# A change to a kernel

A Trainium2 kernel in Tile for eight cores. Each change is traced through the code before it is run; then its result is given, and at the end why.

## The inputs

From the reference program:

~~~python
kernel_name = 'mk_prb_d1_jaxref_r4_5e4d83'
~~~

The reference program's inputs, by name, type and shape, before any split over the cores:

~~~text
L0_attn_x: bfloat16 [2, 1024, 512]
L0_attn_Wq: bfloat16 [512, 512]
L0_attn_Wk: bfloat16 [512, 512]
L0_attn_Wv: bfloat16 [512, 512]
L0_attn_Wg: bfloat16 [512, 512]
L0_attn_Wo: bfloat16 [512, 512]
L0_attn_gamma: bfloat16 [512]
L0_attn_beta: bfloat16 [512]
L0_ffn_up_kernel: bfloat16 [512, 2048]
L0_ffn_up_bias: bfloat16 [2048]
L0_ffn_down_kernel: bfloat16 [2048, 512]
L0_ffn_down_bias: bfloat16 [512]
~~~

## The kernel

This version passes the check below. Parts that the changes do not touch are left out, as marked.

~~~python
from contextlib import ExitStack
import concourse.bass as bass
import concourse.tile as tile
from concourse import mybir
from concourse.libnrt import PhysicalAddress, get_dma_mask_from_physical, logical_to_physical_core_id
BF = mybir.dt.bfloat16
F32 = mybir.dt.float32
I16 = mybir.dt.int16
A = mybir.AluOpType
ACT = mybir.ActivationFunctionType
X = mybir.AxisListType.X
D = 512
# ... lines 13 to 24 left out
def kernel(tc: tile.TileContext, ins: dict, outs: list) -> None:
    nc = tc.nc
    x = ins["L0_attn_x"]
    out = outs[0]
    V, S, P, T = nc.vector, nc.scalar, nc.gpsimd, nc.tensor
    with (
        tc.sbuf_pool(name="sb", bufs=1) as sb,
        tc.psum_pool(name="pm", bufs=2) as pm,
        tc.psum_pool(name="pt", bufs=2) as pt,
# ... lines 34 to 47 stand in the diff
            up_n = mk([128, 4, 256], BF, "up_n")
            dn_n = mk([128, 2, 512], BF, "dn_n")
            wn = {nm: mk([128, 512], BF, "wn_" + nm) for nm in ("g", "v", "k", "q")}
            def load_w(nm):
                nc.scalar.dma_start(out=wn[nm][:], in_=ins["L0_attn_W" + nm][:, :])
# ... lines 53 to 65 left out
            nc.sync.dma_start(out=up_n[:], in_=ins["L0_ffn_up_kernel"].rearrange("(k p) f -> p k f", p=128))
            nc.sync.dma_start(out=dn_n[:], in_=ins["L0_ffn_down_kernel"].rearrange("(k p) f -> p k f", p=128))
            xo = mk([128, 2, 512], BF, "xo")
# ... lines 69 to 82 stand in the diff
                            pattern=[[-1, 128]], channel_multiplier=1)
            L = mk([128, 4, 32], BF, "Lmat")
            Lc = mk([128, 4, 32], BF, "Lc")
            P.memset(L[:], 1.0)
            P.affine_select(out=L[:], in_=L[:], compare_op=A.is_ge, fill=0.0, base=0,
                            pattern=[[32, 4], [1, 32]], channel_multiplier=-1)
            P.affine_select(out=L[:], in_=L[:], compare_op=A.is_ge, fill=0.0, base=-16,
                            pattern=[[-32, 4], [0, 32]], channel_multiplier=1)
            P.affine_select(out=L[:], in_=L[:], compare_op=A.is_ge, fill=0.0, base=31,
                            pattern=[[32, 4], [0, 32]], channel_multiplier=-1)
            P.memset(Lc[:], -1.0)
# ... lines 94 to 101 left out
            P.memset(H[:], 1.0)
            P.affine_select(out=H[:], in_=H[:], compare_op=A.is_ge, fill=0.0, base=0,
                            pattern=[[-16, 8]], channel_multiplier=1)
            P.affine_select(out=H[:], in_=H[:], compare_op=A.is_ge, fill=0.0, base=15,
                            pattern=[[16, 8]], channel_multiplier=-1)
            cm = mk([128, 4, 32], I16, "cmask")
            P.memset(cm[:], 1)
            cmask = mk([128, 8, 32], I16, "cmask8")
            for g in range(4):
                P.affine_select(out=cm[32 * g:32 * g + 32, 0, :], in_=cm[32 * g:32 * g + 32, 0, :],
                                compare_op=A.is_ge, fill=0, base=0, pattern=[[1, 32]], channel_multiplier=-1)
# ... lines 113 to 118 stand in the diff
            P.memset(nhalf[:], -0.5)
            dfull = [mk([128, 32, 17], F32, f"dfull{i}") for i in range(2)]
            M = [mk([128, 32, 17], F32, f"M{i}") for i in range(2)]
            Ts = [mk([128, 32, 17], BF, f"T{i}") for i in range(2)]
# ... lines 123 to 125 left out
            def quant(pq, wt, G, tag, E):
                am = mk([128, G, 4], F32, tag + "am")
                g = G // len(pq)
                for k, part in enumerate(pq):
# ... lines 130 to 144 left out
                xs = mk([128, G, 32, 4], BF, tag + "xs")
                E["xs"].tensor_tensor(out=xs[:], in0=wt, in1=over_rows(inv), op=A.mult)
# ... lines 147 to 165 left out
                qf = mk([128, G, 128], BF, tag + "qf")
                E["qf"].tensor_tensor(out=qf[:].rearrange("p g (j b) -> p g j b", j=32), in0=xs[:],
                                in1=over_rows(sc), op=A.mult)
                yield qf
            def steps(g, n):
                for _ in range(n):
                    r = next(g)
                return r
            def evac(eng, out, in_):
                return S.copy(out=out, in_=in_) if eng is S else eng.tensor_copy(out, in_)
# ... lines 176 to 188 left out
            q1 = mk([128, 1024], BF, "q1")
            k1 = mk([128, 1024], BF, "k1")
# ... lines 191 to 200 stand in the diff
                S.activation(out=mean[nm][:], in_=sm[:], func=ACT.Copy, scale=-1.0 / D)
            def shift(E, out, in_, col):
                if E is V:
                    V.tensor_scalar(out=out, in0=in_, scalar1=col, scalar2=None, op0=A.add)
                elif E is S:
                    S.activation(out=out, in_=in_, func=ACT.Identity, bias=col)
                else:
                    P.tensor_tensor(out=out, in0=in_, in1=col.to_broadcast([128, 512]), op=A.add)
            def w_centre(nm, E):
                shift(E, wc[nm][:], wn[nm][:], mean[nm][:])
            def w_transpose(nm):
                p_w = pw.tile([128, 4, 128], BF, name="p_w", tag="w")
                for kt in range(4):
                    T.transpose(p_w[:, kt, :], wc[nm][:, 128 * kt:128 * kt + 128], ident[:])
                psum["w" + nm] = p_w
            def w_evac(nm):
                S.activation(out=wT[:, :, wT_at[nm], :], in_=psum["w" + nm][:], func=ACT.Copy,
                             scale=-1.0 if nm == "g" else 1.0)
# ... lines 219 to 224 left out
            def x_evac(n0, eng):
                evac(eng, xT[:, :, 128 * n0:128 * n0 + 256].rearrange("p k (i t) -> p k i t", i=2), psum["x", n0][:])
            def gram(n0):
                p_gm = pw.tile([128, 2, 129], F32, name="p_gm", tag="w")
                for i in range(2):
                    for kt in range(4):
                        xs = xT[:, kt, 128 * (n0 + i):128 * (n0 + i) + 128]
                        T.matmul(p_gm[:, i, 0:128], lhsT=xs, rhs=xs, start=kt == 0, stop=kt == 3)
                    for kt in range(4):
                        xs = xT[:, kt, 128 * (n0 + i):128 * (n0 + i) + 128]
                        T.matmul(p_gm[:, i, 128:129], lhsT=xs, rhs=onesm[:, 0:1], start=kt == 0, stop=kt == 3)
                psum["gm", n0] = p_gm
            def sums(n0):
                p_gm = pw.tile([128, 2, 129], F32, name="p_gm", tag="w")
                for i in range(2):
                    for kt in range(4):
                        xs = xT[:, kt, 128 * (n0 + i):128 * (n0 + i) + 128]
                        T.matmul(p_gm[:, i, 128:129], lhsT=xs, rhs=onesm[:, 0:1], start=kt == 0, stop=kt == 3)
                psum["gm", n0] = p_gm
            def sums_read(n0):
# ... lines 245 to 251 stand in the diff
                    n = n0 + i
                    dj = mk([128, 128], F32, f"dj{n}")
                    V.scalar_tensor_tensor(out=dj[:], in0=psum["gm", n0][:, i, 0:128], scalar=1.0 / D, in1=ident[:],
                                           op0=A.mult, op1=A.mult, accum_out=ss[:, n:n + 1])
# ... lines 256 to 259 left out
            def rstd_a(hf):
                n4 = slice(4 * hf, 4 * hf + 4)
                V.scalar_tensor_tensor(out=m2[:, n4], in0=sx[:, n4], scalar=1.0 / (D * D), in1=sx[:, n4], op0=A.mult, op1=A.mult)
                V.scalar_tensor_tensor(out=ss[:, n4], in0=ss[:, n4], scalar=EPS, in1=m2[:, n4], op0=A.add, op1=A.subtract)
            def rstd_b(hf):
                n4 = slice(4 * hf, 4 * hf + 4)
                S.activation(out=lv[hf][:], in_=ss[:, n4], func=ACT.Ln)
                S.activation(out=rs[:, n4], in_=lv[hf][:], func=ACT.Exp, scale=-0.5)
            def rstd_c(hf):
                n4 = slice(4 * hf, 4 * hf + 4)
                V.scalar_tensor_tensor(out=rs2[:, n4], in0=rs[:, n4], scalar=32.0 ** -0.5, in1=rs[:, n4], op0=A.mult, op1=A.mult)
            def vg(n0):
# ... lines 272 to 278 left out
            def ez_read(n0):
                for n in (n0, n0 + 1):
                    S.activation(out=ez[:, n, :], in_=psum["vg", n0][:, n - n0, 128:256], func=ACT.Exp, scale=rs[:, n:n + 1])
            def vt_read(n0, E=V):
# ... lines 283 to 286 left out
                    V.tensor_scalar(out=vt[:, n, :], in0=psum["vg", n0][:, n - n0, 0:128], scalar1=rs2[:, n:n + 1],
                                    scalar2=None, op0=A.mult)
            def gate_clamp(hf):
                _, n4 = halves(hf)
                V.tensor_scalar(out=ez[:, n4, :], in0=ez[:, n4, :], scalar1=1e18, scalar2=None, op0=A.min)
            def gate(hf):
                _, n4 = halves(hf)
                S.activation(out=gt[:, n4, :], in_=ez[:, n4, :], func=ACT.Ln, bias=1.0)
            def decay(hf):
# ... lines 296 to 304 left out
            def en_read(hf):
                S.activation(out=en[:, halves(hf)[0]], in_=psum["b", hf][:], func=ACT.Exp, scale=1.0)
            def ep_read(hf):
                S.activation(out=ep[:, halves(hf)[0]], in_=psum["b", hf][:], func=ACT.Exp, scale=-1.0)
            def half_sums(hf):
                V.tensor_copy(hs[:, 32 * hf:32 * hf + 32], psum["h", hf][:].rearrange("p a b -> p (a b)"))
            ds = [mk([128, 16], F32, f"ds{hf}") for hf in range(2)]
            dd = [mk([128, 16], F32, f"dd{hf}") for hf in range(2)]
            def decay_sum(hf):
# ... lines 314 to 320 left out
            def decay_exp(hf):
                S.activation(out=dd[hf][:], in_=ds[hf][:], func=ACT.Exp, scale=-1.0)
            def decay_full(hf):
                P.tensor_copy(dfull[hf][:, :, 0:16], dd[hf][:].unsqueeze(1).to_broadcast([128, 32, 16]))
            def qk(nm, hf):
# ... lines 326 to 331 left out
            def qk_read(nm, hf):
                sl, _ = halves(hf)
                dst, e = (k1, en) if nm == "k" else (q1, ep)
                V.scalar_tensor_tensor(out=dst[:, sl], in0=e[:, sl], scalar=1e30, in1=psum[nm, hf][:],
                                       op0=A.min, op1=A.mult)
            def k_transpose(hf):
                p_kt = pt.tile([128, 4, 128], BF, name="p_kt", tag="tr")
                for i in range(4):
                    n = 4 * hf + i
                    T.transpose(p_kt[:, i, :], k1[:, 128 * n:128 * n + 128], ident[:])
                psum["kt", hf] = p_kt
            def k_evac(hf, E=S):
                evac(E, kt_[:, halves(hf)[1], :], psum["kt", hf][:])
            mvo = mk([128, 2, 2], F32, "mvo")
# ... lines 346 to 358 stand in the diff
                P.tensor_tensor(out=rso[:], in0=veo[:], in1=nhalf[:], op=A.pow)
            xn = [mk([128, 4, 32, 4], BF, f"xn{t}") for t in range(2)]
            def own_norm(t):
                V.tensor_scalar(out=xn[t][:], in0=xo[:, t, :].rearrange("p (k b j) -> p k j b", j=32, b=4),
                                scalar1=mvo[:, 0, t:t + 1], scalar2=rso[:, t:t + 1], op0=A.subtract, op1=A.mult)
            def own_transpose(t):
                p_x = pt.tile([128, 4, 128], BF, name="p_xn", tag="tr")
                for i in range(4):
                    T.transpose(p_x[:, i, :], xn[t][:, i].rearrange("p a b -> p (a b)"), ident[:])
                psum["xn", t] = p_x
            def own_evac(t, eng):
                evac(eng, xnT[:, :, 128 * t:128 * t + 128], psum["xn", t][:])
            ub = mk([128, 16], F32, "ub")
            ubp = mk([8, 2, 32, 4], BF, "ubp")
# ... lines 373 to 444 stand in the diff
            wt_dn = mk([128, 8, 32, 4], BF, "wt_dn")
            dn_src, qd = [], []
            def dn_transpose():
                p_dn = pq.tile([128, 8, 128], BF, name="p_dn", tag="q")
                dn_src.append(p_dn[:].rearrange("p g (b j) -> p g b j", j=32))
                for dq in range(4):
# ... lines 451 to 457 stand in the diff
                           in_=dn_src[0][:, 4 * ch:4 * ch + 4])
            def dn_back(ch):
                pb = pt.tile([128, 2, 256], BF, name="pb_dn", tag="tr")
                for fh in range(2):
                    for dq in range(2):
                        T.transpose(pb[:, fh, 128 * dq:128 * dq + 128], d_qf[ch][:, 2 * dq + fh, :], ident[:])
                psum["pd", ch] = pb
            def dn_pack(ch, E=S):
                evac(E, dnq[ch][:], psum["pd", ch][:].rearrange("p a b -> p (a b)"))
            def dn_send(ch):
                inc = cc.remote_dma_broadcast_einops(wdn[:, ch], dnq[ch][:], remote_sem=cc.sems[1 + ch],
                                                     repeat="R p c -> S p R c")
                cc.wait_inc(cc.sems[1 + ch], inc, acquire=[wdn[:, ch]])
            res = mk([128, 2, 512], BF, "res")
# ... lines 472 to 502 stand in the diff
                        yield c, c // 4, c % 4, slice(32 * (c % 4), 32 * (c % 4) + 32), slice(32 * h, 32 * h + 32), h
            def after(ins, done):
                tc.add_manual_dep(ins.ins, done.ins.name, mybir.DependencyInfo(
                    mybir.DependencyClass.Sync, mybir.DependencyReason.DATA),
                    reason="row tiles of one bank in turn")
            def scores(hf, done=()):
                done = list(done)
                for c, n, s, sp, hp, h in chunks(hf):
                    cs = slice(32 * c, 32 * c + 32)
                    m = T.matmul(GL[sp, h, 0, n, :], lhsT=k1[hp, cs], rhs=q1[hp, cs], start=True, stop=True)
# ... lines 513 to 518 left out
            def states_read(hf, E=S):
# ... lines 520 to 548 left out
            def inter(hf, marked):
                for c, n, s, sp, hp, h in chunks(hf):
                    if c == 0:
                        continue
                    st = Ts[0][hp, :, c - 1] if hf == 0 else Ts[1][hp, :, c - 16]
                    m = T.matmul(GL[hp, s, 0, n, :], lhsT=st, rhs=q1[hp, 32 * c:32 * c + 32], start=False,
# ... lines 555 to 558 left out
            def y_read(i, E):
                evac(E, y[i][:].rearrange("p n s t -> p s n t"), GL[:, 2 * i:2 * i + 2, 0, :])
            def y_send():
                inc_y = 0
# ... lines 563 to 570 stand in the diff
            ms = mk([128, 2, 2], F32, "ms")
            var = mk([128, 2], F32, "var")
            ry = mk([128, 2], F32, "ry")
            att = mk([128, 2, 512], F32, "att")
            def y_square(E=V):
                if E is S:
                    S.activation(out=ysq[:], in_=yr[:], func=ACT.Square)
                else:
                    E.tensor_tensor(out=ysq[:], in0=yr[:], in1=yr[:], op=A.mult)
            def y_sums():
                p_s = pt.tile([128, 2, 2], F32, name="p_s", tag="tr")
                for t in range(2):
                    for k, src in enumerate((yr, ysq)):
                        for j in range(4):
                            T.matmul(p_s[:, k, t:t + 1], lhsT=src[:, 4 * t + j, :], rhs=onesm[:, 0:1], start=j == 0, stop=j == 3)
                psum["ps"] = p_s
            e2 = mk([128, 2], F32, "e2")
            def y_eps():
                P.tensor_scalar(out=e2[:], in0=veo[:], scalar1=EPS, scalar2=None, op0=A.mult)
            def y_var():
                p_s = psum["ps"]
                V.tensor_copy(ms[:], p_s[:])
                V.scalar_tensor_tensor(out=var[:], in0=ms[:, 0, :], scalar=-1.0 / (D * D), in1=ms[:, 0, :], op0=A.mult, op1=A.mult)
                V.scalar_tensor_tensor(out=var[:], in0=ms[:, 1, :], scalar=1.0 / D, in1=var[:], op0=A.mult, op1=A.add)
# ... lines 595 to 606 stand in the diff
                return c0 % 256, slice(c0, c0 + (128 if z else 256))
            def down(ch, t, z=""):
                if ("d", t) not in psum:
                    psum["d", t] = po.tile([128, 512], F32, name=f"p_d{t}")
                o, cs = part(ch, z)
                for r in range(8):
                    for fh in range(2):
                        w0 = 256 * fh + o
                        T.matmul(psum["d", t][:, cs], lhsT=hT[:, 2 * r + fh, 128 * t:128 * t + 128],
                                 rhs=wdn[:, ch, r, w0:w0 + cs.stop - cs.start], start=r == 0 and fh == 0,
                                 stop=r == 7 and fh == 1)
            def result(ch, t, z=""):
                _, cs = part(ch, z)
                V.tensor_tensor(out=res[:, t, cs], in0=psum["d", t][:, cs], in1=att[:, t, cs], op=A.add)
# ... lines 621 to 623 left out
            ):
                def psum_pools(*names):
                    return [stack.enter_context(tc.psum_pool(name=nm, bufs=n)) for nm, n in names]
                pw, pq = psum_pools(("pw", 2), ("pq", 2))
                p_dummy = pm.tile([128, 512], F32, name="p_dummy", tag="mm")
# ... lines 629 to 868 stand in the diff
                            inc = sum(get_dma_mask_from_physical(logical_to_physical_core_id(first + o), dst.phys).bit_count()
                                      for o in range(1, 8))
                            cc.wait_inc(cc.sems[4 + k], inc, acquire=[gath[:, 1:8, t, cs]])
                            nc.sync.dma_start(out=out[t, 0:128, cs], in_=res[:, t, cs])
                            nc.sync.dma_start(out=out[t, 128:1024, cs].rearrange("(r p) d -> p r d", p=128),
                                              in_=gath[:, 1:8, t, cs])
~~~

## The check

Each version is built for the chip and then run in the instruction-level simulator with its race detector on. The run must end, and the outputs must be finite and agree with the reference within bounds. A version can fail by a data race, a semaphore race, a deadlock, NaN or inf, wrong values, a read of memory that it has not written, or a refusal by the build. The simulator fills memory that was never written with NaN and refuses most reads of bytes that still belong to an earlier tile. Tile gives a tile its slot at its first write; tiles of one tag take their slots in the order in which the code first writes them, while other ready work may be reordered; a deadlock over slots is found when the kernel is built.

## Change 1, to the kernel above

~~~diff
--- before.py
+++ after.py
@@ -34,14 +34,14 @@
     ):
         def mk(shape, dt, name):
             return sb.tile(shape, dt, name=name)
-        wup = mk([128, 8, 1024], BF, "wup")
+        wup = mk([128, 2, 8, 512], BF, "wup")
         wdn = mk([128, 2, 8, 512], BF, "wdn")
         yr = mk([128, 8, 128], BF, "yr")
         gath = mk([128, 8, 2, 512], BF, "gath")
         with tc.collective(
             replica_groups=[list(range(8))],
             shared_outs=[wup[:], wdn[:], yr[:], gath[:]],
-            sems=9,
+            sems=10,
         ) as cc:
             pid = nc.sync.partition_id()
             bidx = nc.sync.snap(pid // 4)
@@ -69,14 +69,14 @@
             nc.sync.dma_start(
                 out=xo[:], in_=x[:, bass.ds(pid * 128, 128), :].rearrange("b p d -> p b d"))
             ubr = mk([8, 256], BF, "ubr")
-            dbb = mk([128, 512], BF, "dbb")
-            gbc = mk([128, 512], BF, "gbc")
-            bbc = mk([128, 512], BF, "bbc")
+            gbr = mk([8, 128], BF, "gbr")
+            dbr = mk([1, 512], BF, "dbr")
             nc.sync.dma_start(out=ubr[:], in_=ins["L0_ffn_up_bias"].rearrange("(r f) -> r f", r=8))
+            nc.sync.dma_start(out=gbr[0:4, :], in_=ins["L0_attn_gamma"].rearrange("(r f) -> r f", r=4))
+            nc.sync.dma_start(out=gbr[4:8, :], in_=ins["L0_attn_beta"].rearrange("(r f) -> r f", r=4))
+            nc.sync.dma_start(out=dbr[:], in_=ins["L0_ffn_down_bias"].rearrange("(o f) -> o f", o=1))
             wo_n = mk([128, 4, 512], BF, "wo_n")
             nc.sync.dma_start(out=wo_n[:], in_=ins["L0_attn_Wo"].rearrange("(k p) f -> p k f", p=128))
-            for row, nm in ((gbc, "L0_attn_gamma"), (bbc, "L0_attn_beta"), (dbb, "L0_ffn_down_bias")):
-                nc.sync.dma_start(out=row[:], in_=ins[nm][:].partition_broadcast(128))
             ident = mk([128, 128], BF, "ident")
             P.memset(ident[:], 0.0)
             P.affine_select(out=ident[:], in_=ident[:], compare_op=A.not_equal, fill=1.0, base=0,
@@ -113,6 +113,9 @@
             V.tensor_copy(cmask[:], cm[:, 0:1, :].to_broadcast([128, 8, 32]))
             onesm = mk([128, 128], BF, "onesm")
             P.memset(onesm[:], 1.0)
+            sel = mk([1, 2], BF, "sel")
+            P.memset(sel[:, 0:1], 0.0)
+            P.memset(sel[:, 1:2], 1.0)
             Asb = mk([128, 4, 8, 32], BF, "Asb")
             V.memset(Asb[:], 0.0)
             nhalf = mk([128, 2], F32, "nhalf")
@@ -191,10 +194,10 @@
             kt_ = mk([128, 8, 128], BF, "k1t")
             hs = mk([128, 64], F32, "hs")
             mean = {}
+            junk = mk([128, 512], BF, "junk")
             psum = {}
             wc = {nm: mk([128, 512], BF, "wc_" + nm) for nm in "gvkq"}
             def w_mean(nm):
-                junk = mk([128, 512], BF, "junk" + nm)
                 sm = mk([128, 1], F32, "wsum" + nm)
                 S.activation(out=junk[:], in_=wn[nm][:], func=ACT.Copy, accum_out=sm[:])
                 mean[nm] = mk([128, 1], F32, "wnm" + nm)
@@ -245,7 +248,6 @@
                 V.tensor_copy(sx[:, n0:n0 + 2], psum["gm", n0][:, :, 128])
             def x_square(n0):
                 for n in (n0, n0 + 1):
-                    junk = mk([128, 512], BF, f"junkx{n}")
                     S.activation(out=junk[:], in_=xb[:, n, :], func=ACT.Square, scale=D ** -0.5, accum_out=ss[:, n:n + 1])
             def gram_read(n0):
                 for i in range(2):
@@ -346,13 +348,19 @@
             rso = mk([128, 2], F32, "rso")
             veo = mk([128, 2], F32, "veo")
             xnT = mk([128, 4, 256], BF, "xnT")
-            so = mk([128, 2, 2], F32, "so")
             def own_sum(i):
                 t, k = i // 2, i % 2
-                junk = mk([128, 512], BF, f"junko{i}")
-                S.activation(out=junk[:], in_=xo[:, t, :], func=(ACT.Copy, ACT.Square)[k], accum_out=so[:, k, t:t + 1])
+                S.activation(out=junk[:], in_=xo[:, t, :], func=(ACT.Copy, ACT.Square)[k], scale=(1.0 / D, D ** -0.5)[k],
+                             accum_out=mvo[:, k, t:t + 1])
+            def own_bn(t):
+                st = mk([128, 6], F32, f"bst{t}")
+                mv = mk([128, 2], F32, f"bmv{t}")
+                V.bn_stats(out=st[:], in_=xo[:, t, :])
+                V.bn_aggr(out=mv[:], in_=st[:])
+                V.tensor_copy(mvo[:, 0, t:t + 1], mv[:, 0:1])
+                V.scalar_tensor_tensor(out=mvo[:, 1, t:t + 1], in0=mv[:, 0:1], scalar=mv[:, 0:1], in1=mv[:, 1:2],
+                                       op0=A.mult, op1=A.add)
             def own_stats():
-                P.tensor_scalar(out=mvo[:], in0=so[:], scalar1=1.0 / D, scalar2=None, op0=A.mult)
                 P.tensor_tensor(out=veo[:], in0=mvo[:, 0, :], in1=mvo[:, 0, :], op=A.mult)
                 P.tensor_tensor(out=veo[:], in0=mvo[:, 1, :], in1=veo[:], op=A.subtract)
                 P.tensor_scalar(out=veo[:], in0=veo[:], scalar1=EPS, scalar2=None, op0=A.add)
@@ -373,72 +381,52 @@
             def ub_pack(E=P):
                 E.tensor_copy(ubp[:], ubr[:].rearrange("p (h b j) -> p h j b", j=32, b=4))
             def vectors():
-                p_g = pt.tile([128, 16], BF, name="p_g", tag="tr")
+                p_g = pt.tile([128, 24], BF, name="p_g", tag="tr")
                 for fh in range(2):
                     T.transpose(p_g[:, 8 * fh:8 * fh + 8], ubp[:, fh].rearrange("p a b -> p (a b)"), ident[0:8, 0:8])
+                T.transpose(p_g[:, 16:24], gbr[:], ident[0:8, 0:8])
                 psum["vec"] = p_g
             def vectors_read():
                 p_g = psum["vec"]
                 V.tensor_copy(ub[:], p_g[:, 0:16])
-            wog = mk([128, 4, 512], BF, "wog")
+                V.tensor_copy(gf[:], p_g[:, 16:20])
+                V.tensor_copy(gb[:].rearrange("p c t -> p t c"), p_g[:, 16:24].rearrange("p (t c) -> p t c", t=2))
+            gf = mk([128, 4], F32, "gf")
+            gb = mk([128, 4, 2], BF, "gb")
+            woT = mk([128, 4, 512], BF, "woT")
             wgT = mk([128, 4, 512], BF, "wgT")
-            gs = mk([128, 4], F32, "gs")
-            bs = mk([128, 4], F32, "bs")
-            gneg = mk([128, 4], F32, "gneg")
-            bcol = mk([128, 4], BF, "bcol")
-            wob = [mk([128, 512], BF, f"wob{o}") for o in range(4)]
-            def times(o, mode, out, row, acc):
-                if mode == 0:
-                    V.scalar_tensor_tensor(out=out, in0=wo_n[:, o, :], scalar=1.0, in1=row[:], op0=A.mult, op1=A.mult,
-                                           accum_out=acc[:, o:o + 1])
+            cb = mk([2, 512], BF, "cb")
+            def wo_transpose(ct):
+                p_w = pt.tile([128, 4, 128], BF, name="p_wo", tag="tr")
+                for o in range(4):
+                    T.transpose(p_w[:, o, :], wo_n[:, o, 128 * ct:128 * ct + 128], ident[:])
+                psum["wo", ct] = p_w
+            def wo_evac(ct, eng):
+                evac(eng, woT[:, ct, :], psum["wo", ct][:].rearrange("p a b -> p (a b)"))
+            def wo_gamma(ct, E):
+                if E is S:
+                    S.activation(out=wgT[:, ct, :], in_=woT[:, ct, :], func=ACT.Copy, scale=gf[:, ct:ct + 1])
                 else:
-                    P.tensor_tensor(out=out, in0=wo_n[:, o, :], in1=row[:], op=A.mult)
-            def wo_gamma(o, mode):
-                times(o, mode, wog[:, o, :], gbc, gs)
-            def wo_beta(o, mode):
-                times(o, mode, wob[o][:], bbc, bs)
-            def row_sum(in_, acc, name):
-                junk = mk([128, 512], BF, name)
-                S.activation(out=junk[:], in_=in_, func=ACT.Copy, accum_out=acc)
-            def wo_gamma_sum(o):
-                row_sum(wog[:, o, :], gs[:, o:o + 1], f"junkgs{o}")
-            def wo_beta_sum(o):
-                row_sum(wob[o][:], bs[:, o:o + 1], f"junkbs{o}")
-            def wo_means():
-                P.tensor_scalar(out=gneg[:], in0=gs[:], scalar1=-1.0 / D, scalar2=None, op0=A.mult)
-            def wo_centre(o, E):
-                shift(E, wog[:, o, :], wog[:, o, :], gneg[:, o:o + 1])
-            def wo_transpose(o):
-                p_w = pt.tile([128, 4, 128], BF, name="p_wo", tag="tr")
+                    V.tensor_scalar(out=wgT[:, ct, :], in0=woT[:, ct, :], scalar1=gf[:, ct:ct + 1], scalar2=None, op0=A.mult)
+            def const_rows():
+                psum["cb"] = pt.tile([2, 512], F32, name="p_cb", tag="tr")
                 for ct in range(4):
-                    T.transpose(p_w[:, ct, :], wog[:, o, 128 * ct:128 * ct + 128], ident[:])
-                psum["wo", o] = p_w
-            def wo_evac(o, eng):
-                evac(eng, wgT[:, :, 128 * o:128 * o + 128], psum["wo", o][:])
-            bias_sb = mk([128, 512], F32, "bias_sb")
-            xob = mk([128, 2, 512], F32, "xob")
-            def bias_col():
-                P.tensor_copy(bcol[:], bs[:])
-            def bias():
-                psum["bi"] = pt.tile([128, 4, 128], F32, name="p_bi", tag="tr")
-                for o in range(4):
-                    T.matmul(psum["bi"][:, o, :], lhsT=bcol[:, o:o + 1].to_broadcast([128, 128]), rhs=ident[:],
-                             start=True, stop=True)
-            def bias_read():
-                V.tensor_tensor(out=bias_sb[:], in0=psum["bi"][:].rearrange("p o c -> p (o c)"), in1=dbb[:], op=A.add)
-            def xo_bias(t, E=P):
-                E.tensor_tensor(out=xob[:, t, :], in0=xo[:, t, :], in1=bias_sb[:], op=A.add)
+                    T.matmul(psum["cb"][:], lhsT=gb[:, ct, :], rhs=woT[:, ct, :], start=ct == 0, stop=False)
+                T.matmul(psum["cb"][:], lhsT=sel[:], rhs=dbr[:], start=False, stop=True)
+            def const_rows_read(E):
+                evac(E, cb[:], psum["cb"][:])
             hT = mk([128, 16, 256], BF, "hT")
-            def up(r):
+            def up(fh, g):
                 p_u = pm.tile([128, 2, 256], F32, name="p_u", tag="mm")
-                for fh in range(2):
+                for k in range(2):
                     for i in range(4):
-                        o = i * 256 + fh * 128
-                        T.matmul(p_u[:, fh, :], lhsT=wup[:, r, o:o + 128], rhs=xnT[:, i, :], start=i == 0, stop=i == 3)
-                psum["u", r] = p_u
-            def gelu(r):
-                for fh in range(2):
-                    S.activation(out=hT[:, 2 * r + fh, :], in_=psum["u", r][:, fh, :], func=ACT.Gelu_apprx_tanh,
+                        T.matmul(p_u[:, k, :], lhsT=wup[:, fh, 2 * g + k, 128 * i:128 * i + 128], rhs=xnT[:, i, :],
+                                 start=i == 0, stop=i == 3)
+                psum["u", fh, g] = p_u
+            def gelu(fh, g):
+                for k in range(2):
+                    r = 2 * g + k
+                    S.activation(out=hT[:, 2 * r + fh, :], in_=psum["u", fh, g][:, k, :], func=ACT.Gelu_apprx_tanh,
                                  bias=ub[:, 8 * fh + r:8 * fh + r + 1])
             dnq = [mk([128, 512], BF, f"dnq{ch}") for ch in range(2)]
             d_qf = [None, None]
@@ -451,7 +439,7 @@
                     for fh in range(2):
                         T.transpose(p_dn[:, 2 * dq + fh, :], dn_n[:, fh, 128 * dq:128 * dq + 128], ident[:])
                 for ch in range(2):
-                    qd.append(quant([dn_src[0][:, 4 * ch:4 * ch + 4]], wt_dn[:, 4 * ch:4 * ch + 4], 4, f"d{ch}", ({"xs": P, "as": P, "qf": V}, {"xs": V, "as": P, "qf": V})[ch]))
+                    qd.append(quant([dn_src[0][:, 4 * ch:4 * ch + 4]], wt_dn[:, 4 * ch:4 * ch + 4], 4, f"d{ch}", ({"xs": V, "as": P, "qf": P}, {"xs": P, "as": V, "qf": V})[ch]))
             def dn_copy():
                 for ch in range(2):
                     S.copy(out=wt_dn[:, 4 * ch:4 * ch + 4].rearrange("p g j b -> p g b j"),
@@ -472,31 +460,30 @@
             warm = mk([128, 512], BF, "warm")
             wt_up = mk([128, 8, 32, 4], BF, "wt_up")
             up_src = []
+            qu, u_qf = [None, None], [None, None]
             def up_transpose(nh):
                 p_up = pq.tile([128, 4, 128], BF, name="p_up", tag="q")
                 for kt in range(4):
                     T.transpose(p_up[:, kt, :], up_n[:, kt, 128 * nh:128 * nh + 128], ident[:])
                 up_src.append(p_up[:].rearrange("p g (b j) -> p g b j", j=32))
+                qu[nh] = quant([up_src[-1]], wt_up[:, 4 * nh:4 * nh + 4], 4, f"u{nh}", ({"xs": P, "as": P, "qf": P}, {"xs": P, "as": V, "qf": P})[nh])
+                src[nh] = up_src[-1]
+            src = [None, None]
             def up_copy(nh):
-                S.copy(out=wt_up[:, 4 * nh:4 * nh + 4].rearrange("p g j b -> p g b j"), in_=up_src[nh])
-            upq = mk([128, 4, 2, 32, 4], BF, "upq")
-            pb_up = []
-            def up_back(u_qf):
-                for i in range(2):
-                    pb = (pq, pt)[i].tile([128, 2, 256], BF, name="pb_up", tag=("q", "tr")[i])
-                    for k in range(2):
-                        for nh in range(2):
-                            T.transpose(pb[:, k, 128 * nh:128 * nh + 128], u_qf[:, 4 * nh + 2 * i + k, :], ident[:])
-                    pb_up.append(pb)
-            def up_pack(i, eng):
-                for k in range(2):
-                    evac(eng, upq[:, 2 * i + k].rearrange("p h j b -> p h b j"),
-                         pb_up[i][:, k].rearrange("p (h b j) -> p h b j", j=32, h=2))
-            def up_send():
+                S.copy(out=wt_up[:, 4 * nh:4 * nh + 4].rearrange("p g j b -> p g b j"), in_=src[nh])
+            upq = mk([128, 2, 4, 32, 4], BF, "upq")
+            pb_up = [None, None]
+            def up_back(nh):
+                pb_up[nh] = pt.tile([128, 4, 128], BF, name="pb_up", tag="tr")
+                for kt in range(4):
+                    T.transpose(pb_up[nh][:, kt, :], u_qf[nh][:, kt, :], ident[:])
+            def up_pack(nh, eng):
+                evac(eng, upq[:, nh].rearrange("p k j b -> p k b j"), pb_up[nh][:].rearrange("p k (b j) -> p k b j", j=32))
+            def up_send(nh):
                 inc_u = cc.remote_dma_broadcast_einops(
-                    wup[:], upq[:].rearrange("p i h j b -> p (i h j b)"), remote_sem=cc.sems[0],
+                    wup[:, nh], upq[:, nh].rearrange("p i j b -> p (i j b)"), remote_sem=cc.sems[3 + nh],
                     repeat="R p c -> S p R c")
-                cc.wait_inc(cc.sems[0], inc_u, acquire=[wup[:]])
+                cc.wait_inc(cc.sems[3 + nh], inc_u, acquire=[wup[:, nh]])
             def chunks(hf):
                 for c in range(16 * hf, 16 * hf + 16):
                     for h in range(4):
@@ -563,8 +550,8 @@
                 for i in range(2):
                     inc_y += cc.remote_dma_broadcast_einops(
                         yr[:, :, 64 * i:64 * i + 64], y[i][:].rearrange("p n s t -> p (n s t)"),
-                        remote_sem=cc.sems[3], rearrange="R p (S t) -> S p R t")
-                cc.wait_inc(cc.sems[3], inc_y, acquire=[yr[:]])
+                        remote_sem=cc.sems[0], rearrange="R p (S t) -> S p R t")
+                cc.wait_inc(cc.sems[0], inc_y, acquire=[yr[:]])
             def gelu_table():
                 S.preload_act_table_set("gelu_apprx_tanh_and_others")
             ysq = mk([128, 8, 128], BF, "ysq")
@@ -595,12 +582,26 @@
                 V.tensor_tensor(out=var[:], in0=var[:], in1=e2[:], op=A.add)
             def y_rstd():
                 P.tensor_tensor(out=ry[:], in0=var[:], in1=nhalf[:], op=A.pow)
+            ycol = mk([128, 2, 2], BF, "ycol")
+            yrow = mk([2, 2, 128], BF, "yrow")
+            def y_cols():
+                P.tensor_scalar(out=ycol[:, :, 0], in0=ms[:, 0, :], scalar1=-1.0 / D, scalar2=None, op0=A.mult)
+                P.tensor_tensor(out=ycol[:, :, 1], in0=var[:], in1=ry[:], op=A.mult)
+            def y_rows():
+                p_r = pt.tile([2, 2, 128], BF, name="p_r", tag="tr")
+                for t in range(2):
+                    T.transpose(p_r[:, t, :], ycol[:, t, :], ident[:])
+                psum["rt"] = p_r
+            def y_rows_read():
+                V.tensor_copy(yrow[:], psum["rt"][:])
             def attn(t):
                 psum["o", t] = po.tile([128, 512], F32, name=f"p_o{t}")
                 for j in range(4):
-                    T.matmul(psum["o", t][:], lhsT=yr[:, 4 * t + j, :], rhs=wgT[:, j, :], start=j == 0, stop=j == 3)
+                    T.matmul(psum["o", t][:], lhsT=yr[:, 4 * t + j, :], rhs=wgT[:, j, :], start=j == 0, stop=False)
+            def attn_fin(t):
+                T.matmul(psum["o", t][:], lhsT=yrow[:, t, :], rhs=cb[:], start=False, stop=True)
             def attn_read(t):
-                V.scalar_tensor_tensor(out=att[:, t, :], in0=psum["o", t][:], scalar=ry[:, t:t + 1], in1=xob[:, t, :],
+                V.scalar_tensor_tensor(out=att[:, t, :], in0=psum["o", t][:], scalar=ry[:, t:t + 1], in1=xo[:, t, :],
                                        op0=A.mult, op1=A.add)
             def part(ch, z):
                 c0 = 256 * ch + (128 if z == "b" else 0)
@@ -629,240 +630,235 @@
                 V.memset(warm[:], 0.0)
                 for _ in range(5):
                     T.matmul(p_dummy[:], lhsT=warm[:, 0:128], rhs=warm[:], start=True, stop=True)
-                qu = quant(up_src, wt_up[:], 8, "u", {"xs": P, "as": V, "qf": V})
                 w_mean("g")
                 w_mean("v")
+                w_centre("g", V)
+                w_transpose("g")
                 w_mean("k")
-                w_centre("v", V)
                 x_transpose(0)
-                w_centre("g", P)
+                w_evac("g")
+                w_centre("v", P)
                 w_mean("q")
-                w_transpose("v")
                 x_evac(0, V)
                 x_transpose(2)
-                w_evac("v")
+                w_centre("q", S)
                 gram(0)
-                w_centre("q", P)
+                w_centre("k", P)
                 x_evac(2, V)
-                w_transpose("g")
+                x_square(4)
+                w_transpose("v")
                 gram_read(0)
                 x_transpose(4)
-                w_evac("g")
-                w_centre("k", P)
                 x_transpose(6)
-                x_evac(4, V)
                 gram(2)
-                x_evac(6, S)
+                x_evac(4, S)
+                x_evac(6, V)
+                up_transpose(0)
+                gram_read(2)
+                up_transpose(1)
+                w_evac("v")
+                steps(qu[0], 1)
+                up_copy(1)
+                vg(0)
+                rstd_a(0)
+                up_copy(0)
+                steps(qu[1], 1)
+                own_sum(3)
+                ub_pack()
+                own_sum(0)
+                sums(4)
+                own_bn(1)
                 vg(2)
-                gram_read(2)
-                rstd_a(0)
+                own_sum(1)
+                sums_read(4)
+                rstd_b(0)
+                steps(qu[0], 3)
+                own_stats()
                 gram(6)
-                rstd_b(0)
+                ez_read(0)
+                steps(qu[1], 3)
+                rstd_c(0)
                 ez_read(2)
-                gram(4)
-                rstd_c(0)
-                ub_pack()
+                vt_read(0)
+                w_transpose("k")
+                wo_transpose(3)
+                vt_read(2, S)
                 gram_read(6)
-                own_sum(1)
-                up_transpose(0)
-                up_transpose(1)
-                vt_read(2)
-                own_sum(0)
-                gram_read(4)
-                vg(0)
-                own_sum(2)
-                steps(qu, 1)
-                up_copy(1)
+                wo_transpose(1)
+                vg(4)
+                y_eps()
+                w_evac("k")
+                gate_clamp(0)
+                steps(qu[1], 1)
+                own_norm(0)
+                wo_evac(3, S)
+                own_norm(1)
+                qk("k", 0)
+                gate(0)
+                steps(qu[0], 1)
+                rstd_a(1)
+                wo_evac(1, S)
+                steps(qu[1], 3)
+                rstd_b(1)
+                decay(0)
+                ez_read(4)
+                steps(qu[1], 2)
+                own_transpose(0)
                 vg(6)
-                rstd_a(1)
-                vt_read(0)
-                up_copy(0)
-                rstd_b(1)
-                steps(qu, 1)
+                ep_read(0)
+                rstd_c(1)
+                steps(qu[1], 2)
+                vt_read(4, S)
+                half_sums(0)
+                steps(qu[0], 3)
+                u_qf[1] = steps(qu[1], 1)
+                wo_transpose(2)
+                en_read(0)
                 dn_transpose()
-                wo_beta(2, 1)
+                own_evac(0, V)
+                wo_evac(2, S)
+                w_transpose("q")
+                qk_read("k", 0)
                 ez_read(6)
-                rstd_c(1)
-                steps(qu, 3)
-                w_transpose("k")
-                ez_read(0)
-                vectors()
-                w_transpose("q")
+                own_transpose(1)
+                steps(qu[0], 2)
+                up_back(1)
                 steps(qd[0], 1)
-                steps(qu, 1)
-                w_evac("k")
-                vg(4)
-                vectors_read()
                 w_evac("q")
+                qk("k", 1)
+                up_pack(1, S)
+                own_evac(1, V)
+                gate_clamp(1)
+                dn_copy()
+                k_transpose(0)
+                steps(qd[0], 3)
+                wo_transpose(0)
+                decay_sum(0)
+                qk("q", 0)
+                k_evac(0, V)
+                up_send(1)
+                decay_exp(0)
+                wo_evac(0, V)
+                gate(1)
+                decay_full(0)
+                steps(qu[0], 2)
+                vt_read(6, S)
                 steps(qd[1], 1)
-                wo_beta_sum(2)
-                vt_read(6)
-                qk("k", 0)
-                ez_read(4)
+                decay(1)
+                u_qf[0] = steps(qu[0], 1)
+                qk("q", 1)
+                qk_read("q", 0)
+                en_read(1)
+                ep_read(1)
                 steps(qd[1], 3)
-                gate_clamp(0)
-                dn_copy()
-                wo_beta(3, 1)
-                qk("q", 1)
-                vt_read(4)
-                steps(qu, 3)
-                gate(0)
-                qk("k", 1)
-                wo_beta(0, 1)
-                wo_beta_sum(3)
-                gate_clamp(1)
-                own_sum(3)
-                steps(qu, 2)
-                decay(0)
-                wo_gamma(1, 1)
-                qk("q", 0)
-                gate(1)
-                ep_read(0)
-                own_stats()
-                half_sums(0)
-                steps(qu, 2)
-                decay(1)
-                en_read(0)
-                decay_sum(0)
-                wo_gamma_sum(1)
-                u_qf = steps(qu, 1)
-                en_read(1)
-                qk_read("k", 0)
-                up_back(u_qf)
-                ep_read(1)
-                y_eps()
-                half_sums(1)
-                wo_gamma(0, 1)
-                own_norm(0)
-                k_transpose(0)
-                up_pack(1, S)
-                qk_read("q", 1)
-                up_pack(0, S)
-                own_transpose(0)
-                decay_sum(1)
-                decay_exp(0)
-                own_norm(1)
-                wo_gamma_sum(0)
-                up_send()
-                decay_full(0)
-                own_evac(0, V)
-                decay_exp(1)
-                gelu_table()
                 qk_read("k", 1)
-                wo_gamma(2, 1)
-                qk_read("q", 0)
-                decay_full(1)
-                k_evac(0, V)
-                wo_beta_sum(0)
+                up_back(0)
+                steps(qd[1], 1)
                 stack.close()
                 (pg,) = psum_pools(("pg", 1))
                 GL = pg.tile([128, 4, 2, 8, 32], F32, name="GL")
                 scores(0)
-                steps(qd[0], 3)
+                up_pack(0, S)
+                half_sums(1)
                 states(0)
-                wo_gamma_sum(2)
-                wo_gamma(3, 0)
+                qk_read("q", 1)
+                vectors()
+                states_read(0)
                 k_transpose(1)
-                steps(qd[0], 1)
-                own_transpose(1)
-                states_read(0)
-                wo_beta(1, 0)
-                own_evac(1, S)
+                decay_sum(1)
+                up_send(0)
+                up(1, 3)
+                vectors_read()
+                decay_exp(1)
+                gelu_table()
                 k_evac(1, V)
-                wo_means()
-                bias_col()
-                steps(qd[0], 3)
-                wo_centre(3, S)
-                bias()
-                wo_centre(2, S)
-                wo_centre(1, V)
-                steps(qd[0], 2)
-                wo_transpose(3)
+                decay_full(1)
+                wo_gamma(2, V)
                 mask(0)
-                wo_centre(0, S)
-                bias_read()
+                const_rows()
+                wo_gamma(0, V)
+                gelu(1, 3)
+                wo_gamma(3, V)
+                wo_gamma(1, V)
+                steps(qd[1], 3)
                 scores(1)
                 states(1)
+                const_rows_read(V)
+                up(1, 1)
                 scan(0)
-                wo_transpose(1)
                 states_read(1)
-                up(5)
-                wo_evac(1, S)
-                xo_bias(1)
+                up(0, 0)
+                gelu(1, 1)
                 mask(1)
-                steps(qd[0], 2)
                 scan(1)
-                xo_bias(0)
-                up(4)
-                gelu(5)
+                up(1, 2)
+                gelu(0, 0)
                 intra(0)
                 intra(1)
-                d_qf[0] = steps(qd[0], 1)
-                gelu(4)
-                steps(qd[1], 1)
-                up(0)
-                wo_evac(3, V)
-                steps(qd[1], 3)
-                dn_back(0)
-                gelu(0)
+                steps(qd[1], 2)
+                gelu(1, 2)
                 marker()
-                up(2)
-                dn_pack(0, V)
-                dn_send(0)
+                up(0, 3)
+                steps(qd[0], 1)
                 marked = marker_read()
                 steps(qd[1], 2)
-                wo_transpose(2)
-                gelu(2)
-                wo_transpose(0)
-                wo_evac(2, V)
+                steps(qd[0], 3)
+                up(0, 2)
+                gelu(0, 3)
+                d_qf[1] = steps(qd[1], 1)
+                steps(qd[0], 2)
+                dn_back(1)
+                gelu(0, 2)
                 inter(0, marked)
-                wo_evac(0, S)
+                dn_pack(1, V)
                 inter(1, marked)
-                steps(qd[1], 2)
-                up(3)
-                d_qf[1] = steps(qd[1], 1)
+                dn_send(1)
+                steps(qd[0], 2)
+                d_qf[0] = steps(qd[0], 1)
+                up(0, 1)
                 y_read(0, S)
                 y_read(1, S)
-                up(6)
-                gelu(3)
+                up(1, 0)
+                gelu(0, 1)
                 y_send()
                 stack.close()
                 (po,) = psum_pools(("po", 1))
-                dn_back(1)
-                gelu(6)
-                up(1)
-                dn_pack(1)
-                up(7)
-                gelu(1)
-                y_square(P)
-                attn(1)
-                gelu(7)
-                attn(0)
-                dn_send(1)
+                dn_back(0)
+                gelu(1, 0)
+                dn_pack(0, V)
+                dn_send(0)
+                down(1, 1)
+                y_square()
                 y_sums()
-                down(0, 1)
+                down(1, 0, 'a')
                 y_var()
                 y_rstd()
+                down(1, 0, 'b')
+                y_cols()
+                y_rows()
+                attn(0)
+                y_rows_read()
+                attn_fin(0)
+                attn(1)
+                attn_read(0)
+                result(1, 0, 'a')
+                attn_fin(1)
+                result(1, 0, 'b')
+                down(0, 1)
                 attn_read(1)
+                result(1, 1)
                 down(0, 0)
-                attn_read(0)
                 result(0, 1)
-                down(1, 1)
                 result(0, 0)
-                down(1, 0, 'a')
-                result(1, 1)
-                down(1, 0, 'b')
-                result(1, 0, 'a')
-                result(1, 0, 'b')
             for arm in tc.SwitchCoreId([mybir.EngineType.Pool, mybir.EngineType.SP], n=128):
                 first = arm.logical - arm.logical % 8
                 r = arm.logical % 8
                 dst = PhysicalAddress.from_phys(logical_to_physical_core_id(first))
-                for k, (c0, w, t) in enumerate(((0, 256, 1), (0, 256, 0), (256, 256, 1), (256, 128, 0), (384, 128, 0))):
+                for k, (c0, w, t) in enumerate(((256, 128, 0), (384, 128, 0), (256, 256, 1), (0, 256, 1), (0, 256, 0))):
                     cs = slice(c0, c0 + w)
                     if True:
                         if r:
-                            cc.remote_dma(gath[:, r, t, cs], res[:, t, cs], remote_sem=cc.sems[4 + k],
+                            cc.remote_dma(gath[:, r, t, cs], res[:, t, cs], remote_sem=cc.sems[5 + k],
                                           pid=dst.pnc, routing_id=dst.rid,
                                           dma_engine_mask=get_dma_mask_from_physical(int(arm), dst.phys))
                         else:
~~~

### Trace

1. The hunks in order.
 - 34: `wup` becomes [128,2,8,512]; `sems=9` becomes 10.
 - 69: three broadcast rows go; `gbr` [8,128] and `dbr` [1,512] come, with their loads.
 - 113: `sel` [1,2].
 - 191, 245: one shared `junk`.
 - 346: `so` goes; `own_sum` writes `mvo`; `own_bn` is new.
 - 373: `vectors` grows to 24 columns; `woT`, `wgT`, `cb`, `const_rows` (tag "tr"); `up(fh, g)` and `gelu(fh, g)`.
 - 451: quant engines for the down weights.
 - 472: two up quantisers, `up_back` in `pt`, `up_send(nh)` on `sems[3 + nh]`.
 - 563: `y_send` moves from `sems[3]` to `sems[0]`.
 - 595: `ycol`, `yrow`, `attn_fin`, and `attn_read` adds `xo`.
 - 629: the schedule, and the gather's `remote_sem=cc.sems[5 + k]`.

2. Size of `wup`: 8·1024 = 8192 elements before, 2·8·512 = 8192 after. No growth.

3. Up layout. `pb_up[nh][:, kt, :]` is the transpose of `u_qf[nh][:, kt, :]`, with columns (b j). `up_pack` writes `upq[:, nh]` as (k j b), and the send carries 512 columns into `wup[:, nh]`, shape [128,8,512]. `up(1,3)` reads `wup[:, 1, 6, 128*i:...]` and then r=7; `gelu(1,3)` writes `hT` rows 13 and 15 with `ub` columns 14 and 15. `up(0,0)` gives rows 0 and 2. The eight pairs called are (1,3), (1,1), (0,0), (1,2), (0,3), (0,2), (0,1), (1,0): all 16 rows exactly once. The layout is consistent.

4. Quantiser step counts. The old `qd[0]` took 1+3+1+3+2+2+1 = 13 steps and the last returned `qf`; the old `qu`, with two parts, took 14. New `qu[0]`: 1,3,1,3,2,2,1 = 13. New `qu[1]`: 1,3,1,3,2,2,1 = 13. New `qd[0]`: 1,3,1,3,2,2,1 = 13. New `qd[1]`: 1,3,1,3,2,2,1 = 13. Each ends on its `qf`. Moving `qf` to `P` reads SBUF tiles `xs` and the scale; the printed `qf` line has no PSUM operand, so the GpSimd rule on PSUM is not touched there.

5. Are the new rows written before they are read? `gbr[0:4]` and `gbr[4:8]` are filled by two DMAs before `vectors` transposes all eight rows with `ident[0:8, 0:8]`. The result is columns 16:24: gamma at 16:20, beta at 20:24. `gf` takes 16:20; `gb[:, c, t]` takes (t c), so `gb[:, ct, :]` is a [128,2] stationary operand of gamma and beta. `sel` is [1,2] with 0 and 1, so the down bias is added to row 1 only. Both memsets start at partition 0. Complete.

6. Arithmetic of the folded centring. `const_rows` gives row 0 = gamma·Wo and row 1 = beta·Wo + bias. `attn_fin` adds `yrow` rows (-mean, and var·ry = sqrt(var)) times `cb`. Then `attn_read` multiplies by `ry`: ry·(y·Wg − mean·gammaWo) + (beta·Wo + bias) + xo, since sqrt(var)·ry = 1. `y_cols` runs after `y_var` and `y_rstd`, so `ms`, `var` and `ry` exist. The group starts in `attn` with `start=j == 0` and ends in `attn_fin` with `start=False`. For t=0 and t=1 the tiles `p_o0` and `p_o1` differ, so no other group clears their bits. The Trainium skill's PSUM page says a first_mm clears the bank; two live tiles do not share one. This closes.

7. `own_bn(1)` and `own_sum(3)` both write `mvo[:, 1, 1]`. The list has `own_sum(3)`, `own_sum(0)`, `own_bn(1)`, `own_sum(1)`. `own_sum(3)` is t=1, k=1: mean square. `own_bn` writes mean and var+mean² for t=1, the same quantity. Redundant but ordered by Tile, and t=0 is covered by 0 and 1. Values agree.

8. The shared `junk` is written only by `S.activation` and read by nobody; Tile tracks the repeated writes. `x_square(4)` fills `ss[:, 4:6]`, `sums_read(4)` fills `sx[:, 4:6]`, and `gram_read(6)` the rest, all before `rstd_a(1)`.

9. Slots of tag "w" (2): `w_transpose("g")`, `gram(0)`, `w_transpose("v")`, `gram(2)`, `sums(4)`, `gram(6)`, then "k" and "q". Each third tile's predecessor has its reader in place: `w_evac("g")`, `gram_read(0)`, `w_evac("v")`, `gram_read(2)`, `sums_read(4)`, `gram_read(6)`. None of those readers needs the later tile. No cycle. Which tags `qk`, `decay` and `vg` use is left out; `half_sums(1)` and `qk_read("q", 1)` now follow `stack.close()`, and whether their tiles lie in a closed pool cannot be settled.

10. Tag "tr" (2), known tiles near the end: `dn_back(1)` read by `dn_pack(1)`, `dn_back(0)` by `dn_pack(0)`, then `y_sums` by `y_var`, `y_rows` by `y_rows_read`. Each reader follows its own writer and needs no later tile of the tag.

11. Semaphores, one by one. `sems[0]`: `y_send` increments and waits `cc.sems[0]`, both changed. `sems[1]`, `sems[2]`: `dn_send`, send and wait both `1 + ch`. `sems[3]`, `sems[4]`: `up_send(0)` and `up_send(1)`, send and wait both `3 + nh`. The gather sends with `remote_sem=cc.sems[5 + k]`, k = 0 to 4, so `sems[5]` to `sems[9]`; with ten semaphores the index fits. Which semaphore does the receiver wait on?

12. The last hunk is `-629,240`, covering old lines 629 to 868, and it ends at the context line `else:`. The line that follows is outside it: `cc.wait_inc(cc.sems[4 + k], inc, acquire=[gath[:, 1:8, t, cs]])`. No hunk changes it. So after the change:
 - k=0: ranks 1 to 7 raise `sems[5]`; rank 0 waits on `sems[4]`.
 - k=2: senders raise `sems[7]`; rank 0 waits on `sems[6]`.
 - k=4: senders raise `sems[9]`; rank 0 waits on `sems[8]`, and nobody waits on `sems[9]`.
 
13. What meets the k=0 wait? `sems[4]` is raised only by `up_send(1)`, and its `inc_u` is already taken by `cc.wait_inc(cc.sems[4], inc_u, ...)`. The k=0 wait asks for a further `inc`, the sum of seven mask bit counts. No remaining instruction on any rank raises `sems[4]`. If the wait counts on from the earlier one, as its name and argument suggest, rank 0 waits for ever. The Trainium skill's page on hangs names an unsatisfiable semaphore wait as a cause of a hang.

14. The alternative: if the wait were on an absolute value that the up increments already reach, rank 0 would read `gath` for k=0 before the remote writes land, a data race. The printed lines do not define `wait_inc`; adding to earlier increments on the same semaphore is the likelier meaning. For k=1 the wait on `sems[5]` would be met by k=0's arrivals, but it stands behind the k=0 wait on SP in code order.

15. Weighing. The layouts, step counts, folded bias and slot orders traced all close, except the unseen PSUM pools of step 9. The gather's sender and receiver disagree by one semaphore on every schedule. The first result is expected to be rank 0 stuck on `sems[4]` with k=0, a hang; a race on `gath` ranks second.

Verdict before the run: it deadlocks (chance of passing: 4 in 100).

### Result

The version deadlocked.

~~~text
concourse.bass_interp.DeadlockException: Deadlock detected!
 Core 0 deadlocked waiting for Sem97 (barrier_Pool_Activation_PE_DVE_SP_release), sem=0 is_ge 1 in instruction I-5519
 Core 0 deadlocked waiting for Sem96 (barrier_Pool_Activation_PE_DVE_SP_gather), sem=3 is_ge 4 in instruction I-5527
~~~

## Trying a fix

Steps 12 and 13 found this fault: the gather raises `cc.sems[5 + k]` while rank 0 announces its count on `cc.sems[4 + k]`. The message fits: core 0 alone hangs, its gather barrier Sem96 at 3 of 4, so one engine never arrives, likely SP, held at the `gath` stores.

~~~diff
--- before.py
+++ after.py
@@ -865,5 +865,5 @@
                             inc = sum(get_dma_mask_from_physical(logical_to_physical_core_id(first + o), dst.phys).bit_count()
                                       for o in range(1, 8))
-                            cc.wait_inc(cc.sems[4 + k], inc, acquire=[gath[:, 1:8, t, cs]])
+                            cc.wait_inc(cc.sems[5 + k], inc, acquire=[gath[:, 1:8, t, cs]])
                             nc.sync.dma_start(out=out[t, 0:128, cs], in_=res[:, t, cs])
                             nc.sync.dma_start(out=out[t, 128:1024, cs].rearrange("(r p) d -> p r d", p=128),
~~~

Send and announcement then use one semaphore for each k, `sems[5]` to `sems[9]`, inside `sems=10`, and `sems[4]` keeps only the count of `up_send(1)`. The patch adds no tile and no instruction. The remaining risk is a second fault that the hang hid: a value outside the bounds in the folded centring, or a race on reused remote buffers. The layouts and the arithmetic traced close, so a pass is likely. Chance of passing: 88 in 100.

The patched version passed the check.

The pass confirms that the one-line patch removes the hang; the patched version was not run on a chip. It cures the fault: `cc.wait_inc` now names the semaphore that the peers raise, for all five values of k. It adds no order and gives up nothing of the change. Sending on `cc.sems[4 + k]` instead was not tried: k=0 would then share `sems[4]` with `up_send(1)`, and its increments would have to be ordered after the wait for the up weights or after the increments which that wait counts. That SP is the missing engine stays likely, not shown.

## Why change 1 failed

The rule comes from the tools' source: `wait_inc`, as it is called here, only declares a count and holds no engine itself; this core's later accesses to the acquired buffer wait for it, and the count announced here is also waited for at the kernel's end. So a declared count that the increments on its semaphore never reach holds its reader for ever. Here `sems[4]` gets the increments of `up_send(1)`, which its own declaration already counts, and none for k=0.

Before the change, sender and declaration both used `4 + k`, and no other transfer used those five semaphores. A chip would be harmed too: in the code no increment exists to satisfy the wait, and the Trainium skill's page on hangs lists unsatisfiable semaphore waits as a cause.

The trace in hindsight. The verdict before the run was right. Step 12 decided it, and step 13 found that nothing raises `sems[4]` again.

Step 14 is false in "it stands behind the k=0 wait on SP": the declaration executes nothing on any engine; what would stand on SP is the `gath` read for k=0.

Step 12 is inexact in "The line that follows": the `inc = sum(...)` statement stands between `else:` and the `cc.wait_inc`. The wait is still outside the hunk, so the finding holds.

Step 13's "If the wait counts on from the earlier one" was a guess; the rule above and the result bear it out, which also closes the race that step 14 weighed for k=0. Step 9's pool doubt rested on left-out lines; the patched version keeps that order and passed.

To carry over. When a change renumbers the semaphores of remote sends, match every `remote_sem` index with the index in its `wait_inc`, including a wait just past the end of the last diff hunk.
